# A change to a kernel

A Trainium2 kernel in raw Bass. Each change is traced through the code before it is run; then its result is given, and at the end why.

## The inputs

The reference program's inputs, by name, type and shape:

~~~text
x: float32 [16, 64, 256]
ctx_512: float32 [16, 64, 64]
L0_xattn_Wq: float32 [2048, 256]
L0_xattn_w_kc_q: float32 [16, 128, 192]
L0_xattn_w_kc_kv: float32 [16, 128, 64]
L0_xattn_W_qr: float32 [16, 192, 64]
L0_xattn_W_kr: float32 [16, 64, 64]
L0_xattn_Wo: float32 [256, 2048]
L0_ffn_router_w: float32 [16, 256]
L0_ffn_expert_bias: float32 [16]
L0_ffn_gate_proj: float32 [16, 256, 224]
L0_ffn_up_proj: float32 [16, 256, 224]
L0_ffn_down_proj: float32 [16, 224, 256]
~~~

## The kernel

This version passes the check below. Parts that the changes do not touch are left out, as marked.

~~~python
from contextlib import ExitStack
import numpy as np
# ... lines 3 to 8 stand in the diff
AX = mybir.AxisListType
P = 128
B, S, D = 16, 64, 256
L, DC = 64, 64
H, K, CQ, R = 16, 128, 192, 64
E, F, TOPK = 16, 224, 4
T = B * S // P
IC = D // P
# ... lines 17 to 24 stand in the diff
        def sem(name):
            return es.enter_context(nc.semaphore(name))
        X = sb("X", [P, T, D])
# ... lines 28 to 41 stand in the diff
        KCB = WORK[0:CQ - P, H * K:].rearrange("p (h k) -> p h k", h=H)
        STAGE = sb("STAGE", [P, 2 * H * D])
        WQ = STAGE[:, 0:H * D].rearrange("p (h i) -> p h i", h=H)
        WO = STAGE[:, H * D:].rearrange("p (h i) -> p h i", h=H)
        WD = STAGE[0:FH, :].rearrange("p (e c i) -> p e c i", e=E, c=2)
        KCKV = sb("KCKV", [P, H, DC])
# ... lines 48 to 56 stand in the diff
        MX = sb("MX", [P, 2, NP])
        SM = sb("SM", [P, 2, NP])
        RI = sb("RI", [P, 2, NP])
# ... lines 60 to 62 left out
        RSTD = sb("RSTD", [P, T])
        ST62 = sb("ST62", [P, 6])
        MV2 = sb("MV2", [P, 2])
# ... lines 66 to 78 stand in the diff
        I4F = sb("I4F", [P, TOPK])
        D4 = sb("D4", [P, TOPK])
# ... lines 81 to 89 stand in the diff
        ACT_T = CA[0:FH, :, :].rearrange("p h d -> p (h d)")[:, 0:4 * P].rearrange("p (b c n) -> p b c n", b=2, c=2)
        bank = [es.enter_context(nc.psum_tensor(f"bank{i}", [P, 512], F32)) for i in range(8)]
        ld = {n: sem(f"ld_{n}") for n in ("x", "kv", "const", "qr", "kc0", "kc1", "wq0", "wq1", "kckv", "wo0", "wo1",
                                          "router", "wgu", "wd")}
        absorb_done = sem("absorb_done")
        setup = sem("setup")
        ln_stats, ln_aggr, ln_eps, ln_rstd, ln_done = (sem(n) for n in ("ln_stats", "ln_aggr", "ln_eps", "ln_rstd", "ln_done"))
        ropa, ropb, ropc = sem("rope_cos"), sem("rope_sin"), sem("rope_done")
        xt_done, xt_evac = sem("xt_done"), sem("xt_evac")
        kvt_done, kvt_evac = sem("kvt_done"), sem("kvt_evac")
        c_done, c_evac = sem("c_done"), sem("c_evac")
        ek_done, ek_evac = sem("ek_done"), sem("ek_evac")
        m_done, m_evac = sem("m_done"), sem("m_evac")
        n_done, n_evac = sem("n_done"), sem("n_evac")
        g_done, g_evac_a, g_evac_v = sem("g_done"), sem("g_evac_act"), sem("g_evac_dve")
        s_done, max_done, sub_done, exp_done = sem("s_done"), sem("max_done"), sem("sub_done"), sem("exp_done")
        sum_done, rcp_done, norm_done = sem("sum_done"), sem("rcp_done"), sem("norm_done")
        pt_done, pt_evac = sem("pt_done"), sem("pt_evac")
        bd_ready = sem("bd_ready")
# ... lines 109 to 128 stand in the diff
                h = slice(8 * g, 8 * g + 8)
                sp.dma_start(KCA[:, h, :], kcqT_a[:, h, :]).then_inc(ld[f"kc{g}"], 16)
                sp.dma_start(KCB[:, h, :], kcqT_b[:, h, :]).then_inc(ld[f"kc{g}"], 16)
            for g in range(2):
                sp.dma_start(WQ[:, 8 * g:8 * g + 8, :], wq[:, 8 * g:8 * g + 8, :]).then_inc(ld[f"wq{g}"], 16)
            sp.dma_start(KCKV[:, :, :], kckv).then_inc(ld["kckv"], 16)
            for g in range(2):
# ... lines 136 to 156 stand in the diff
                gp.tensor_tensor(KT1[:, :, lo:lo + hd], KVD[:, :, src:src + hd],
                                 RS[:, lo:lo + hd].unsqueeze(1).to_broadcast([P, B, hd]), ALU.mult).then_inc(ropa, 1)
            gp.tensor_tensor(KR[:, :, :], KVD[:, :, :], RC[:, :].unsqueeze(1).to_broadcast([P, B, DC]),
                             ALU.mult).then_inc(ropa, 1)
            gp.wait_ge(ropa, 3)
            gp.tensor_tensor(KR[:, :, :], KR[:, :, :], KT1[:, :, :], ALU.add).then_inc(ropc, 1)
            gp.wait_ge(setup, 2)
# ... lines 164 to 169 stand in the diff
                gp.tensor_tensor(BD[:, :, :].rearrange("p b (c d) -> p b c d", c=2),
# ... lines 171 to 179 stand in the diff
            tile(0, first=True)
# ... lines 181 to 189 stand in the diff
                return act.activation(dst, src, ACT.Copy)
            for q in range(4):
                act.wait_ge(xt_done, q + 1)
                evac(XNT[:, :, 2 * q * P:(2 * q + 2) * P],
                     bank[q][:, :].rearrange("p (c n) -> p c n", c=IC)).then_inc(xt_evac, 1)
            for q in range(2):
                act.wait_ge(kvt_done, q + 1)
                evac(KVT[:, 8 * q:8 * q + 8, :],
                     bank[4 + q][:, :].rearrange("p (b l) -> p b l", b=8)).then_inc(kvt_evac, 1)
            for g in range(2):
                h = slice(8 * g, 8 * g + 8)
                act.wait_ge(c_done, g + 1)
                evac(CA[:, h, :], bank[g][:, :].rearrange("p (h d) -> p h d", h=8)).then_inc(c_evac, 1)
                evac(CB[:, h, :], bank[2 + g][0:CQ - P, :].rearrange("p (h d) -> p h d", h=8)).then_inc(c_evac, 1)
            for g in range(2):
                act.wait_ge(ek_done, g + 1)
                evac(EK[:, 8 * g:8 * g + 8, :],
                     bank[4 + g][:, :].rearrange("p (h d) -> p h d", h=8)).then_inc(ek_evac, 1)
            for g in range(4):
                act.wait_ge(m_done, g + 1)
                evac(M[:, :, 4 * g:4 * g + 4, :],
                     bank[6 + g % 2][:, :].rearrange("p (c h d) -> p c h d", c=IC, h=4)).then_inc(m_evac, 1)
# ... lines 212 to 218 stand in the diff
                    act.wait_ge(s_done, 2 * t)
                evac(GD[0:64, 4 * g:4 * g + 4, :, 0:64],
                     bank[g][0:64, :].rearrange("p (q b s) -> p q b s", q=4, b=2)).then_inc(g_evac_a, 1)
            def exp(t, b):
                act.wait_ge(sub_done, 2 * t + b + 1)
                act.activation(PR[:, b, :, :], PR[:, b, :, :], ACT.Exp).then_inc(exp_done, 1)
            def pt(t, b, first=False):
                act.wait_ge(pt_done, 2 * t + b + 1)
                if not first:
                    act.wait_ge(ctx_done, 2 * t + b - 1)
                evac(PT[:, b, :], bank[2 + b][:, :]).then_inc(pt_evac, 1)
# ... lines 230 to 236 stand in the diff
                act.wait_ge(rt, 6 * t + 2)
                act.activation(D4[:, :], D4[:, :], ACT.Exp, accum_out=S4[:, :]).then_inc(top_exp, 1)
            def tile(t, first=False, second=False, last=False):
                exp(t, 0)
                exp(t, 1)
                pt(t, 0, first)
                if not last:
                    g_half(t + 1, 0)
                pt(t, 1, first)
                if not last:
                    g_half(t + 1, 1)
                if not first:
                    xt2(t - 1, second)
                    top(t - 1)
# ... lines 251 to 253 left out
            tile(1, second=True)
            with act.Fori(2, T - 1) as t:
                tile(t)
# ... lines 257 to 279 stand in the diff
            for t in range(T):
                dve.bn_stats(ST6[:, t, :], X[:, t, :]).then_inc(ln_stats, 1)
# ... lines 282 to 285 left out
            dve.tensor_scalar(VE[:, :], MV[:, :, 1], EPS, None, ALU.add).then_inc(ln_eps, 1)
            dve.wait_ge(ln_rstd, 1)
# ... lines 288 to 294 stand in the diff
                    dve.wait_ge(s_done, 2 * t)
                dve.tensor_copy(GD[64:128, 4 * g:4 * g + 4, :, 64:128],
                                bank[g][64:128, :].rearrange("p (q b s) -> p q b s", q=4, b=2)).then_inc(g_evac_v, 1)
            def scores(t, b, first=False):
# ... lines 299 to 301 left out
                dve.tensor_reduce(MX[:, b, :], sc, AX.X, ALU.max).then_inc(max_done, 1)
# ... lines 303 to 305 left out
                dve.tensor_tensor(PR[:, b, :, :], sc, MX[:, b, :].unsqueeze(2).to_broadcast([P, NP, L]),
                                  ALU.subtract).then_inc(sub_done, 1)
            def norm(t, b):
                u = 2 * t + b
                dve.wait_ge(exp_done, u + 1)
                dve.tensor_reduce(SM[:, b, :], PR[:, b, :, :], AX.X, ALU.add).then_inc(sum_done, 1)
# ... lines 312 to 314 left out
                dve.tensor_tensor(PR[:, b, :, :], PR[:, b, :, :], RI[:, b, :].unsqueeze(2).to_broadcast([P, NP, L]),
                                  ALU.mult).then_inc(norm_done, 1)
            def latent(t, b, first=False):
                dve.wait_ge(ctx_done, 2 * t + b + 1)
                if not first:
                    dve.wait_ge(out_done, t)
# ... lines 321 to 327 stand in the diff
                xt = X[:, bass.ds(t, 1), :].rearrange("p a i -> p (a i)")
                dve.tensor_tensor(xt, bank[5][:, 0:D], xt, ALU.add).then_inc(x1_done, 1)
                wait_alone(x1_done, t + 1)
# ... lines 331 to 334 left out
                dve.tensor_scalar(VE2[:, :], MV2[:, 1:2], EPS, None, ALU.add).then_inc(l2_eps, 1)
            def norm2(t, first=False):
# ... lines 337 to 348 stand in the diff
                dve.tensor_scalar(D4[:, :], M8[:, 0:TOPK], M8[:, 0:1], None, ALU.subtract).then_inc(rt, 1)
                dve.max_index(I8[:, :], M8[:, :], LG[:, :]).then_inc(rt, 1)
# ... lines 351 to 370 stand in the diff
                    residual(t - 1)
                norm(t, 0)
                norm(t, 1)
                if not first:
                    norm2(t - 1, second)
                if not last:
                    g_half(t + 1, 0)
# ... lines 378 to 423 stand in the diff
            for g in range(2):
                pe.wait_ge(xt_evac, 4)
# ... lines 426 to 429 left out
                last.then_inc(c_done, 1)
# ... lines 431 to 488 left out
                last.then_inc(s_done, 1)
            def transposed(t, b):
# ... lines 491 to 497 stand in the diff
                pe.wait_ge(bd_ready, t + 1)
                if not first or b:
                    pe.wait_ge(ctx_evac, 2 * t + b)
                pe.matmul(bank[4][:, :], BD[:, b, :], PT[:, b, :], start=True, stop=True).then_inc(ctx_done, 1)
# ... lines 502 to 508 stand in the diff
            def route(t, first=False):
                pe.wait_ge(l2_done, t + 1)
# ... lines 511 to 527 stand in the diff
                    project(t - 1, second)
                transposed(t, 0)
                if not last:
                    queries(t + 1, 0)
                attend(t, 0, first)
                transposed(t, 1)
                if not first:
                    route(t - 1, second)
                if not last:
# ... lines 537 to 591 stand in the diff
    from concourse.bass_utils import run_bass_kernel_spmd
    a = {k: np.asarray(v) for k, v in inputs.items()}
# ... lines 594 to 597 left out
    inv = (np.float32(1.0) / np.float32(10000.0) ** (np.arange(0, DC, 2, dtype=np.float32) / np.float32(DC))).astype(np.float32)
    ang = np.arange(L, dtype=np.float32)[:, None] * inv[None, :]
# ... lines 600 to 611 stand in the diff
        "kcqT_b": w("w_kc_q").transpose(2, 0, 1)[P:],
        "wq": w("Wq").reshape(H, K, D).transpose(1, 0, 2),
        "kckv": w("w_kc_kv").transpose(1, 0, 2),
        "woT": w("Wo").reshape(D, H, K).transpose(2, 1, 0),
        "rwT": f("router_w").reshape(E, IC, P).transpose(2, 1, 0),
# ... lines 617 to 630 stand in the diff
~~~

## The check

Each version is built for the chip and then run in the instruction-level simulator with its race detector on. The run must end, and the outputs must be finite and agree with the reference within bounds. A version can fail by a data race, a semaphore race, a deadlock, NaN or inf, wrong values, a read of memory that it has not written, or a refusal by the build. The simulator fills memory that was never written with NaN and refuses most reads of bytes that still belong to an earlier tile.

## Change 1, to the kernel above

~~~diff
--- before.py
+++ after.py
@@ -3,6 +3,8 @@
 import concourse.bass as bass
 from concourse import mybir
 F32 = mybir.dt.float32
+F16 = mybir.dt.float16
+I32 = mybir.dt.int32
 U32 = mybir.dt.uint32
 ALU = mybir.AluOpType
 ACT = mybir.ActivationFunctionType
@@ -17,8 +19,14 @@
 FH = F // 2
 NP = H // 2
 EPS = 1e-5
-def build(nc, x, ctxd, rope_c, rope_s, wqrT, wkrT, kcqT_a, kcqT_b, wq, kckv, woT,
-          rwT, bias, wgu, wd, ident, half, iota, out):
+XR = D + E
+NT = (B * S * TOPK - E) // P + E
+UN = 4
+NG = -(-NT // UN)
+NOWHERE = 8192
+C_IDN, C_ROPE_C, C_ROPE_S, C_HALF, C_IOTA, C_STEP, C_BELOW, C_G, C_TRI, C_END = (
+    int(v) for v in np.cumsum([0, P, DC, DC, 2, P, T, E * E, 1, P]))
+def build(nc, x, ctxd, const, wqrT, wkrT, kcqT_a, kcqT_b, wq, kckv, woT, rwT, bias, wgu, wd, out):
     with ExitStack() as es:
         def sb(name, shape, dt=F32):
             return es.enter_context(nc.sbuf_tensor(name, shape, dt))
@@ -28,14 +36,20 @@
         XN = sb("XN", [P, T, D])
         XNT = sb("XNT", [P, IC, T * P])
         KVD = sb("KVD", [P, B, DC])
-        RC = sb("RC", [P, DC])
-        RS = sb("RS", [P, DC])
-        HALF = sb("HALF", [P, 2])
+        CN = sb("CN", [P, C_END])
+        IDN = CN[:, C_IDN:C_IDN + P]
+        RC = CN[:, C_ROPE_C:C_ROPE_C + DC]
+        RS = CN[:, C_ROPE_S:C_ROPE_S + DC]
+        HALF = CN[:, C_HALF:C_HALF + 2]
+        IOTA = CN[:, C_IOTA:C_IOTA + E]
+        STEP = CN[:, C_STEP:C_STEP + T]
+        BELOW = CN[:, C_BELOW:C_BELOW + E * E].rearrange("p (e f) -> p e f", e=E)
+        GCOL = CN[:, C_G:C_G + 1]
         KR = sb("KR", [P, B, DC])
-        KT1 = sb("KT1", [P, B, DC])
         KVT = sb("KVT", [P, B, L])
         BD = sb("BD", [P, 2, P])
-        WQR = sb("WQR", [R, H, CQ])
+        QREG = sb("QREG", [P, H * CQ])
+        WQR = QREG[0:R, :].rearrange("p (h q) -> p h q", h=H)
         WKR = sb("WKR", [R, H, DC])
         WORK = sb("WORK", [P, 2 * H * K])
         KCA = WORK[:, 0:H * K].rearrange("p (h k) -> p h k", h=H)
@@ -48,9 +62,10 @@
         CA = sb("CA", [P, H, DC])
         CB = sb("CB", [CQ - P, H, DC])
         EK = sb("EK", [P, H, DC])
+        KT1 = EK
         M = sb("M", [P, IC, H, DC])
         N = sb("N", [P, NP, D])
-        GD = sb("GD", [P, NP, 2, P])
+        GD = QREG[:, 0:NP * 2 * P].rearrange("p (q b n) -> p q b n", q=NP, b=2)
         PR = WORK[:, 0:1024].rearrange("p (b q l) -> p b q l", b=2, q=NP)
         PT = WORK[:, 1024:2048].rearrange("p (b n) -> p b n", b=2)
         CT = WORK[:, 2048:3072].rearrange("p (q n) -> p q n", q=NP)
@@ -66,13 +81,11 @@
         VE2 = sb("VE2", [P, 1])
         RSTD2 = sb("RSTD2", [P, 1])
         MH = sb("MH", [P, 1])
-        XN2 = sb("XN2", [P, D])
-        XN2T = XN[:, :, :].rearrange("p t i -> p (t i)").rearrange("p (c n) -> p c n", c=IC)
+        XE = sb("XE", [P, XR])
+        XN2 = XE[:, 0:D]
         XN2C = sb("XN2C", [P, IC, P])
         RW = sb("RW", [P, IC, E])
         BI = sb("BI", [P, E])
-        IDN = sb("IDN", [P, P])
-        IOTA = sb("IOTA", [P, E])
         LG = sb("LG", [P, E])
         M8 = sb("M8", [P, 8])
         I8 = sb("I8", [P, 8], U32)
@@ -81,9 +94,38 @@
         W4 = sb("W4", [P, TOPK])
         S4 = sb("S4", [P, 1])
         R4 = sb("R4", [P, 1])
-        OH = sb("OH", [P, E, TOPK])
-        OW = sb("OW", [P, E, TOPK])
-        WT = sb("WT", [P, T, E])
+        OH = sb("OH", [P, TOPK, E])
+        OW = sb("OW", [P, TOPK, E])
+        MT = sb("MT", [P, E], F16)
+        IOTAH = sb("IOTAH", [P, P], F16)
+        TRI = sb("TRI", [P, P], F16)
+        ONES = sb("ONES", [P, P], F16)
+        RUN = sb("RUN", [P, E])
+        RK = sb("RK", [P, E])
+        RK4 = sb("RK4", [P, TOPK])
+        RI4 = sb("RI4", [P, TOPK], I32)
+        J4 = sb("J4", [P, TOPK], I32)
+        S4I = sb("S4I", [P, TOPK], I32)
+        S4F = sb("S4F", [P, TOPK])
+        EJ4 = sb("EJ4", [P, TOPK])
+        TOK = sb("TOK", [P, 1])
+        OHS = sb("OHS", [P, TOPK, P], F16)
+        VEJ = sb("VEJ", [P, TOPK, P], F16)
+        CMP = sb("CMP", [P, E, T])
+        TE = sb("TE", [P, E])
+        CUM = sb("CUM", [P, E, E])
+        CI = sb("CI", [P, E])
+        FL = sb("FL", [P, 2, E])
+        EG = sb("EG", [P, 4])
+        TAB = sb("TAB", [1, 2, P], I32)
+        INVF = sb("INVF", [P, P + 1])
+        INVZ = sb("INVZ", [P, P + 1])
+        SLOT = sb("SLOT", [P, P + 1, 2], U32)
+        IDX = sb("IDX", [P, UN, 2], U32)
+        XG = XN[:, 0:5, :].rearrange("p t i -> p (t i)")[:, 0:UN * XR].rearrange("p (u i) -> p u i", u=UN)
+        XGT = XN[:, 5:7, :].rearrange("p t (c n) -> p t c n", c=IC)
+        YW = sb("YW", [P, 2, D])
+        ZERO = sb("ZERO", [P, D])
         WGU = sb("WGU", [P, E, IC, 2 * F])
         SG = WORK[:, 3072:3072 + 2 * F].rearrange("p (b f) -> p b f", b=2)
         AC = WORK[:, 3584:3584 + 2 * F].rearrange("p (b f) -> p b f", b=2)
@@ -109,20 +151,27 @@
         ctx_done, ctx_evac = sem("ctx_done"), sem("ctx_evac")
         out_done, x1_done = sem("out_done"), sem("x1_done")
         l2_stats, l2_aggr, l2_eps, l2_rstd, l2_done = (sem(n) for n in ("l2_stats", "l2_aggr", "l2_eps", "l2_rstd", "l2_done"))
-        xt2_done, xt2_evac, xt2_kept = sem("xt2_done"), sem("xt2_evac"), sem("xt2_kept")
+        xt2_done, xt2_evac = sem("xt2_done"), sem("xt2_evac")
+        ej_done, tok_done, rk_read = sem("ej_done"), sem("tok_done"), sem("rk_read")
         lg_done, lg_read, rt = sem("lg_done"), sem("lg_read"), sem("router_step")
         top_exp, xtra, wt_done = sem("top_exp"), sem("weights_step"), sem("weights_done")
+        casts, mt_done, rk_done, rk = sem("casts"), sem("mt_done"), sem("rk_done"), sem("rank_step")
+        ohs_done, inv_done, tb, tab_done, tab_ready = sem("ohs_done"), sem("inv_done"), sem("table_step"), sem("tab_done"), sem("tab_ready")
+        slots_ready, row_stored, x1_stored, zeroed = sem("slots_ready"), sem("row_stored"), sem("x1_stored"), sem("zeroed")
+        idx_ready, gathered = sem("idx_ready"), [sem(f"gathered{k}") for k in range(UN)]
+        xg_done, xg_evac = sem("xg_done"), sem("xg_evac")
+        scaled, added, merged = sem("scaled"), [sem("added_even"), sem("added_odd")], sem("merged")
         gu_done, silu_done, act_done = sem("gu_done"), sem("silu_done"), sem("act_done")
         at_done, at_evac = sem("at_done"), sem("at_evac")
-        y_done, y_added = sem("y_done"), sem("y_added")
-        stored = sem("stored")
+        y_done = sem("y_done")
+        rows = nc.dram_tensor("rows", (B * S, XR), F32, kind="Internal").ap()
+        odd = nc.dram_tensor("odd", (B * S, D), F32, kind="Internal").ap()
         block = es.enter_context(nc.Block())
         @block.sync
         def _(sp):
             sp.dma_start(X[:, :, :], x).then_inc(ld["x"], 16)
             sp.dma_start(KVD[:, :, :], ctxd).then_inc(ld["kv"], 16)
-            for dst, src in ((RC, rope_c), (RS, rope_s), (IDN, ident), (HALF, half)):
-                sp.dma_start(dst[:, :], src).then_inc(ld["const"], 16)
+            sp.dma_start(CN[:, :], const).then_inc(ld["const"], 16)
             sp.dma_start(WQR[:, :, :], wqrT).then_inc(ld["qr"], 16)
             sp.dma_start(WKR[:, :, :], wkrT).then_inc(ld["qr"], 16)
             for g in range(2):
@@ -136,21 +185,25 @@
                 sp.dma_start(WO[:, 8 * g:8 * g + 8, :], woT[:, 8 * g:8 * g + 8, :]).then_inc(ld[f"wo{g}"], 16)
             for dst, src in ((RW, rwT),):
                 sp.dma_start(dst[:, :, :], src).then_inc(ld["router"], 16)
-            for dst, src in ((BI, bias), (IOTA, iota)):
-                sp.dma_start(dst[:, :], src).then_inc(ld["router"], 16)
+            sp.dma_start(BI[:, :], bias).then_inc(ld["router"], 16)
             sp.dma_start(WGU[:, :, :, :], wgu).then_inc(ld["wgu"], 16)
             sp.wait_ge(m_done, 4)
             sp.wait_ge(n_done, 4)
             sp.dma_start(WD, wd).then_inc(ld["wd"], 16)
-            sp.wait_ge(y_added, E * T)
-            sp.dma_start(out, X[:, :, :]).then_inc(stored, 16)
-            sp.wait_ge(stored, 16)
+            sp.wait_ge(setup, 3)
+            sp.dma_start(odd.rearrange("(t p) i -> p t i", p=P), ZERO[:, :].unsqueeze(1).to_broadcast([P, T, D])).then_inc(zeroed, 16)
+            with sp.Fori(0, T) as t:
+                sp.wait_ge(x1_done, t + 1)
+                sp.dma_start(out[bass.ts(t, P), :], X[:, bass.ds(t, 1), :].rearrange("p a i -> p (a i)")).then_inc(x1_stored, 16)
+                sp.wait_ge(wt_done, t + 1)
+                sp.wait_ge(l2_done, t + 1)
+                sp.dma_start(rows[bass.ts(t, P), :], XE[:, :]).then_inc(row_stored, 16)
         @block.gpsimd
         def _(gp):
             gp.memset(MH[:, :], -0.5).then_inc(setup, 1)
-            gp.memset(GD[:, :, :, :], 0.0).then_inc(setup, 1)
+            gp.memset(ZERO[:, :], 0.0).then_inc(setup, 1)
             gp.wait_ge(ld["kv"], 16)
-            gp.wait_ge(ld["const"], 64)
+            gp.wait_ge(ld["const"], 16)
             hd = DC // 2
             for lo in (0, hd):
                 src = hd - lo
@@ -164,6 +217,8 @@
             gp.wait_ge(ln_eps, 1)
             gp.tensor_tensor(RSTD[:, :], VE[:, :], MH[:, :].to_broadcast([P, T]), ALU.pow).then_inc(ln_rstd, 1)
             gp.wait_ge(ropc, 1)
+            gp.wait_ge(c_done, 2)
+            gp.memset(GD[:, :, :, :], 0.0).then_inc(setup, 1)
             def tile(t, first=False):
                 if not first:
                     gp.wait_ge(ctx_done, 2 * t)
@@ -171,9 +226,6 @@
                                  KR[:, bass.ds(2 * t, 2), :].unsqueeze(2).to_broadcast([P, 2, 2, DC]),
                                  HALF[:, :].unsqueeze(1).unsqueeze(3).to_broadcast([P, 2, 2, DC]),
                                  ALU.mult).then_inc(bd_ready, 1)
-            def keep(t):
-                gp.wait_ge(xt2_evac, t + 1)
-                gp.tensor_copy(XN2T[:, :, bass.ts(t, P)], XN2C[:, :, :]).then_inc(xt2_kept, 1)
             def rstd2(t):
                 gp.wait_ge(l2_eps, t + 1)
                 gp.tensor_tensor(RSTD2[:, :], VE2[:, :], MH[:, :], ALU.pow).then_inc(l2_rstd, 1)
@@ -181,9 +233,44 @@
             with gp.Fori(1, T) as t:
                 tile(t)
                 rstd2(t - 1)
-                keep(t - 1)
             rstd2(T - 1)
-            keep(T - 1)
+            gp.wait_ge(row_stored, 16 * T)
+            gp.wait_ge(x1_stored, 16 * T)
+            gp.wait_ge(zeroed, 16)
+            def value(n):
+                return n if isinstance(n, int) else gp.to_reg(n)
+            def gather(n, k):
+                n = value(n)
+                gp.wait_ge(zeroed, 16)
+                gp.wait_ge(idx_ready, n)
+                gp.indirect_dma_start(out=XG[:, k, :], out_offset=None, in_=rows,
+                                      in_offset=bass.IndirectOffsetOnAxis(ap=IDX[:, k, 0:1], axis=0)).then_inc(gathered[k], 16)
+            def add(g, n, k, first=False):
+                g1, n = value(g + 1), value(n)
+                gp.wait_ge(zeroed, 16)
+                gp.wait_ge(scaled, g1)
+                if not first:
+                    gp.wait_ge(added[k % 2], n)
+                gp.indirect_dma_start(out=out if k % 2 == 0 else odd,
+                                      out_offset=bass.IndirectOffsetOnAxis(ap=IDX[:, k, 1:2], axis=0),
+                                      in_=YW[:, k % 2, :], in_offset=None, bounds_check=B * S - 1, oob_is_err=False,
+                                      compute_op=ALU.add).then_inc(added[k % 2], 16)
+            for k in range(UN - 1):
+                gather(k + 1, k)
+            def body(q, first=False, last=False):
+                for k in range(UN):
+                    if k == 0 or not last:
+                        gather(UN * q + k + UN, (k + UN - 1) % UN)
+                    add(UN * q + k, 32 * q + 16 * (k // 2), k, first and k < 2)
+            body(0, first=True)
+            with gp.Fori(1, NG - 1) as q:
+                body(q)
+            body(NG - 1, last=True)
+            for k in range(2):
+                gp.wait_ge(added[k], 16 * NG * UN // 2)
+            gp.dma_start(out.rearrange("(t p) i -> p t i", p=P), odd.rearrange("(t p) i -> p t i", p=P),
+                         accum_op=ALU.add).then_inc(merged, 16)
+            gp.wait_ge(merged, 16)
         @block.scalar
         def _(act):
             def evac(dst, src):
@@ -212,7 +299,7 @@
             for j in range(4):
                 act.wait_ge(n_done, j + 1)
                 evac(N[:, 2 * j:2 * j + 2, :], bank[j][:, :].rearrange("p (h o) -> p h o", h=2)).then_inc(n_evac, 1)
-            act.wait_ge(setup, 2)
+            act.wait_ge(setup, 3)
             def g_half(t, g, first=False):
                 act.wait_ge(g_done, 2 * t + g + 1)
                 if not first:
@@ -230,7 +317,6 @@
             def xt2(t, first=False):
                 act.wait_ge(xt2_done, t + 1)
                 if not first:
-                    act.wait_ge(xt2_kept, t)
                     act.wait_ge(lg_done, t)
                 evac(XN2C[:, :, :], bank[6][:, 0:IC * P].rearrange("p (c n) -> p c n", c=IC)).then_inc(xt2_evac, 1)
             def top(t):
@@ -257,23 +343,45 @@
             tile(T - 1, last=True)
             xt2(T - 1)
             top(T - 1)
-            def expert(e, first=False):
-                for t in range(T + 1):
-                    if t < T:
-                        act.wait_ge(gu_done, T * e + t + 1)
-                        if not first or t >= 2:
-                            act.wait_ge(act_done, T * e + t - 1)
-                        act.activation(SG[:, t % 2, :], bank[t % 2][:, 0:F], ACT.Silu).then_inc(silu_done, 1)
-                    if t > 0:
-                        u = t - 1
-                        act.wait_ge(at_done, T * e + u + 1)
-                        if not first or u >= 2:
-                            act.wait_ge(y_done, T * e + u - 1)
-                        evac(ACT_T[:, u % 2, :, :],
-                             bank[2 + u % 2][0:FH, 0:2 * P].rearrange("p (c n) -> p c n", c=2)).then_inc(at_evac, 1)
-            expert(0, True)
-            with act.Fori(1, E) as e:
-                expert(e)
+            act.wait_ge(tab_ready, 1)
+            act.wait_ge(slots_ready, 1)
+            def index(col, k):
+                act.activation(IDX[:, k, :], SLOT[:, bass.ds(col, 1), :].rearrange("p a i -> p (a i)"), ACT.Copy).then_inc(idx_ready, 1)
+            def column(g):
+                return act.value_load(TAB[0:1, 1:2, bass.ds(g, 1)].rearrange("p a b -> p (a b)"), min_val=0, max_val=P)
+            for k in range(UN - 1):
+                index(column(k), k)
+            def rows_t(g, k, n, first=False):
+                act.wait_ge(xg_done, g + 1)
+                if not first or k >= 2:
+                    act.wait_ge(gu_done, g - 1)
+                evac(XGT[:, k % 2, :, :], bank[k % 2][:, 0:IC * P].rearrange("p (c n) -> p c n", c=IC)).then_inc(xg_evac, 1)
+            def silu(g, k, first=False):
+                act.wait_ge(gu_done, g + 1)
+                if not first or k >= 2:
+                    act.wait_ge(act_done, g - 1)
+                act.activation(SG[:, k % 2, :], bank[2 + k % 2][:, 0:F], ACT.Silu).then_inc(silu_done, 1)
+            def act_t(g, k, first=False):
+                act.wait_ge(at_done, g + 1)
+                if not first or k >= 2:
+                    act.wait_ge(y_done, g - 1)
+                evac(ACT_T[:, k % 2, :, :], bank[4 + k % 2][0:FH, 0:2 * P].rearrange("p (c n) -> p c n", c=2)).then_inc(at_evac, 1)
+            def body(q, first=False, last=False):
+                for k in range(UN):
+                    g = UN * q + k
+                    if k == 0 or not last:
+                        m = (k + UN - 1) % UN
+                        col = column(g + UN - 1)
+                        if not first or k > 0:
+                            act.wait_ge(added[m % 2], 32 * q + 16 * ((k + 1) // 2))
+                        index(col, m)
+                    rows_t(g, k, 0, first)
+                    silu(g, k, first)
+                    act_t(g, k, first)
+            body(0, first=True)
+            with act.Fori(1, NG - 1) as q:
+                body(q)
+            body(NG - 1, last=True)
         @block.vector
         def _(dve):
             dve.wait_ge(ld["x"], 16)
@@ -288,7 +396,7 @@
             for t in range(T):
                 dve.tensor_scalar(XN[:, t, :], X[:, t, :], MV[:, t, 0:1], RSTD[:, t:t + 1],
                                   ALU.subtract, ALU.mult).then_inc(ln_done, 1)
-            dve.wait_ge(setup, 2)
+            dve.wait_ge(setup, 3)
             def g_half(t, g, first=False):
                 dve.wait_ge(g_done, 2 * t + g + 1)
                 if not first:
@@ -321,7 +429,7 @@
                 dve.tensor_copy(CT[:, :, 64 * b:64 * b + 64],
                                 bank[4][:, :].rearrange("p (q s) -> p q s", q=NP)).then_inc(ctx_evac, 1)
             def wait_alone(s, n):
-                dve.wait_ge(setup, 2)
+                dve.wait_ge(setup, 3)
                 dve.wait_ge(s, n)
             def residual(t):
                 dve.wait_ge(out_done, t + 1)
@@ -337,12 +445,13 @@
                 dve.wait_ge(l2_rstd, t + 1)
                 if not first:
                     dve.wait_ge(xt2_done, t)
+                    dve.wait_ge(row_stored, 16 * t)
                 xt = X[:, bass.ds(t, 1), :].rearrange("p a i -> p (a i)")
                 dve.tensor_scalar(XN2[:, :], xt, MV2[:, 0:1], RSTD2[:, :], ALU.subtract, ALU.mult).then_inc(l2_done, 1)
             def router(t):
                 r = 6 * t
                 dve.wait_ge(lg_done, t + 1)
-                dve.tensor_tensor(LG[:, :], bank[7][:, 0:E], BI[:, :], ALU.add).then_inc(lg_read, 1)
+                dve.tensor_tensor(LG[:, :], bank[5][:, 0:E], BI[:, :], ALU.add).then_inc(lg_read, 1)
                 wait_alone(lg_read, t + 1)
                 dve.max(M8[:, :], LG[:, :]).then_inc(rt, 1)
                 dve.wait_ge(rt, r + 1)
@@ -351,20 +460,51 @@
                 dve.wait_ge(rt, r + 3)
                 dve.tensor_copy(I4F[:, :], I8[:, 0:TOPK]).then_inc(rt, 1)
                 dve.wait_ge(rt, r + 4)
-                dve.tensor_tensor(OH[:, :, :], IOTA[:, :].unsqueeze(2).to_broadcast([P, E, TOPK]),
-                                  I4F[:, :].unsqueeze(1).to_broadcast([P, E, TOPK]), ALU.is_equal).then_inc(rt, 1)
+                dve.tensor_tensor(OH[:, :, :], IOTA.unsqueeze(1).to_broadcast([P, TOPK, E]),
+                                  I4F[:, :].unsqueeze(2).to_broadcast([P, TOPK, E]), ALU.is_equal).then_inc(rt, 1)
+                dve.wait_ge(rt, r + 5)
+                with nc.allow_low_precision(reason="a sum of at most one 1 is exact"):
+                    dve.tensor_reduce(MT[:, :], OH[:, :, :].rearrange("p k e -> p e k"), AX.X, ALU.add).then_inc(mt_done, 1)
                 dve.wait_ge(top_exp, t + 1)
                 dve.reciprocal(R4[:, :], S4[:, :]).then_inc(rt, 1)
                 dve.wait_ge(rt, r + 6)
                 dve.tensor_scalar(W4[:, :], D4[:, :], R4[:, :], None, ALU.mult).then_inc(xtra, 1)
                 dve.wait_ge(xtra, 2 * t + 1)
-                dve.tensor_tensor(OW[:, :, :], OH[:, :, :], W4[:, :].unsqueeze(1).to_broadcast([P, E, TOPK]),
+                dve.tensor_tensor(OW[:, :, :], OH[:, :, :], W4[:, :].unsqueeze(2).to_broadcast([P, TOPK, E]),
                                   ALU.mult).then_inc(xtra, 1)
                 dve.wait_ge(xtra, 2 * t + 2)
-                dve.tensor_reduce(WT[:, bass.ds(t, 1), :].rearrange("p a e -> p (a e)"), OW[:, :, :], AX.X,
-                                  ALU.add).then_inc(wt_done, 1)
+                dve.tensor_reduce(XE[:, D:XR], OW[:, :, :].rearrange("p k e -> p e k"), AX.X, ALU.add).then_inc(wt_done, 1)
                 dve.wait_ge(wt_done, t + 1)
-            def tile(t, first=False, second=False, last=False):
+            def rank(t, first=False):
+                r = 7 * t
+                dve.wait_ge(rk_done, t + 1)
+                dve.tensor_tensor(RK[:, :], bank[5][:, 256:256 + E], RUN[:, :], ALU.add).then_inc(rk, 1)
+                dve.wait_ge(rk, r + 1)
+                dve.tensor_tensor(RUN[:, :], bank[5][:, 256 + E:256 + 2 * E], RUN[:, :], ALU.add).then_inc(rk_read, 1)
+                dve.tensor_tensor(OW[:, :, :], OH[:, :, :], RK[:, :].unsqueeze(1).to_broadcast([P, TOPK, E]),
+                                  ALU.mult).then_inc(rk, 1)
+                dve.wait_ge(rk, r + 2)
+                dve.tensor_reduce(RK4[:, :], OW[:, :, :], AX.X, ALU.add).then_inc(rk, 1)
+                dve.wait_ge(rk, r + 3)
+                dve.tensor_copy(RI4[:, :], RK4[:, :]).then_inc(rk, 1)
+                dve.wait_ge(rk, r + 4)
+                dve.tensor_scalar(J4[:, :], RI4[:, :], 7, None, ALU.arith_shift_right).then_inc(rk, 1)
+                dve.tensor_scalar(S4I[:, :], RI4[:, :], P - 1, None, ALU.bitwise_and).then_inc(rk, 1)
+                dve.wait_ge(rk, r + 6)
+                dve.tensor_copy(S4F[:, :], S4I[:, :]).then_inc(rk, 1)
+                dve.scalar_tensor_tensor(EJ4[:, :], I4F[:, :], float(T), J4[:, :], ALU.mult, ALU.add).then_inc(ej_done, 1)
+                dve.wait_ge(rk, r + 7)
+                if not first:
+                    dve.wait_ge(inv_done, t)
+                for k in range(TOPK):
+                    dve.tensor_scalar(OHS[:, k, :], IOTAH[:, :], S4F[:, k:k + 1], None, ALU.is_equal).then_inc(ohs_done, 1)
+                dve.wait_ge(ej_done, t + 1)
+                for k in range(TOPK):
+                    dve.tensor_scalar(VEJ[:, k, :], IOTAH[:, :], EJ4[:, k:k + 1], TOK[:, :],
+                                      ALU.is_equal, ALU.mult).then_inc(ohs_done, 1)
+                dve.wait_ge(ohs_done, 8 * t + 8)
+                dve.tensor_scalar(TOK[:, :], TOK[:, :], float(P), None, ALU.add).then_inc(tok_done, 1)
+            def tile(t, first=False, second=False, last=False, third=False):
                 scores(t, 0, first)
                 scores(t, 1, first)
                 if not first:
@@ -378,46 +518,86 @@
                 latent(t, 0, first)
                 if not last:
                     g_half(t + 1, 1)
+                if not (first or second):
+                    rank(t - 2, third)
                 if not first:
                     router(t - 1)
                 latent(t, 1, first)
-            dve.wait_ge(ld["router"], 48)
+            dve.tensor_copy(IOTAH[:, :], CN[:, C_IOTA:C_IOTA + P]).then_inc(casts, 1)
+            dve.tensor_copy(TRI[:, :], CN[:, C_TRI:C_TRI + P]).then_inc(casts, 1)
+            dve.memset(ONES[:, :], 1.0).then_inc(casts, 1)
+            dve.memset(RUN[:, :], 0.0).then_inc(casts, 1)
+            dve.memset(INVF[:, P:P + 1], 0.0).then_inc(casts, 1)
+            dve.tensor_scalar(TOK[:, :], GCOL, 1.0, None, ALU.add).then_inc(casts, 1)
+            dve.wait_ge(casts, 6)
+            dve.wait_ge(ld["router"], 32)
             g_half(0, 0, True)
             g_half(0, 1, True)
             tile(0, first=True)
             tile(1, second=True)
-            with dve.Fori(2, T - 1) as t:
+            tile(2, third=True)
+            with dve.Fori(3, T - 1) as t:
                 tile(t)
             tile(T - 1, last=True)
             residual(T - 1)
             norm2(T - 1)
+            rank(T - 2)
             router(T - 1)
-            def expert(e, first=False):
-                for t in range(T + 2):
-                    if t < T:
-                        dve.wait_ge(silu_done, T * e + t + 1)
-                        if not first or t >= 2:
-                            dve.wait_ge(at_done, T * e + t - 1)
-                        dve.tensor_tensor(AC[:, t % 2, :], SG[:, t % 2, :], bank[t % 2][:, F:2 * F], ALU.mult).then_inc(act_done, 1)
-                    if t > 1:
-                        u = t - 2
-                        dve.wait_ge(y_done, T * e + u + 1)
-                        if not first:
-                            dve.wait_ge(y_added, T * (e - 1) + u + 1)
-                        dve.scalar_tensor_tensor(X[:, u, :], bank[4 + u % 2][:, 0:D],
-                                                 WT[:, u, bass.ds(e, 1)] if not first else WT[:, u, 0:1],
-                                                 X[:, u, :], ALU.mult, ALU.add).then_inc(y_added, 1)
-            expert(0, True)
-            with dve.Fori(1, E) as e:
-                expert(e)
+            rank(T - 1)
+            dve.wait_ge(rk_read, T)
+            steps = [0]
+            def table(ins):
+                steps[0] += 1
+                ins.then_inc(tb, 1)
+                dve.wait_ge(tb, steps[0])
+            table(dve.tensor_tensor(CMP[:, :, :], RUN[:, :].unsqueeze(2).to_broadcast([P, E, T]),
+                                    STEP.unsqueeze(1).to_broadcast([P, E, T]), ALU.is_gt))
+            table(dve.tensor_reduce(TE[:, :], CMP[:, :, :], AX.X, ALU.add))
+            table(dve.tensor_tensor(CUM[:, :, :], TE[:, :].unsqueeze(1).to_broadcast([P, E, E]), BELOW, ALU.mult))
+            table(dve.tensor_reduce(CI[:, :], CUM[:, :, :], AX.X, ALU.add))
+            table(dve.tensor_tensor(CI[:, :], CI[:, :], TE[:, :], ALU.add))
+            table(dve.tensor_scalar(FL[:, 0, :], CI[:, :], GCOL, None, ALU.is_le))
+            table(dve.tensor_tensor(FL[:, 1, :], FL[:, 0, :], TE[:, :], ALU.mult))
+            table(dve.tensor_reduce(EG[:, 0:2], FL[:, :, :], AX.X, ALU.add))
+            table(dve.scalar_tensor_tensor(EG[:, 2:3], EG[:, 0:1], float(T), EG[:, 1:2], ALU.mult, ALU.subtract))
+            table(dve.tensor_scalar(EG[:, 3:4], EG[:, 2:3], GCOL, float(P), ALU.add, ALU.min))
+            table(dve.tensor_scalar(EG[:, 2:3], EG[:, 0:1], float(E - 1), None, ALU.min))
+            dve.wait_ge(tab_done, 1)
+            dve.tensor_copy(TAB[:, :, :], bank[6][0:1, 0:2 * P].rearrange("p (a n) -> p a n", a=2)).then_inc(tab_ready, 1)
+            dve.wait_ge(inv_done, T)
+            table(dve.tensor_copy(INVF[:, 0:P], bank[7][:, 0:P]))
+            table(dve.tensor_scalar(INVZ[:, :], INVF[:, :], 0.0, float(NOWHERE), ALU.is_equal, ALU.mult))
+            table(dve.tensor_scalar(SLOT[:, :, 0], INVF[:, :], -1.0, 0.0, ALU.add, ALU.max))
+            dve.scalar_tensor_tensor(SLOT[:, :, 1], INVF[:, :], -1.0, INVZ[:, :], ALU.add, ALU.add).then_inc(slots_ready, 1)
+            def product(g, k, first=False):
+                dve.wait_ge(silu_done, g + 1)
+                if not first or k >= 2:
+                    dve.wait_ge(at_done, g - 1)
+                dve.tensor_tensor(AC[:, k % 2, :], SG[:, k % 2, :], bank[2 + k % 2][:, F:2 * F], ALU.mult).then_inc(act_done, 1)
+            def weigh(g, k, n, first=False):
+                e = dve.value_load(TAB[0:1, 0:1, bass.ds(g, 1)].rearrange("p a b -> p (a b)"), min_val=0, max_val=E - 1)
+                dve.wait_ge(y_done, g + 1)
+                if not first:
+                    dve.wait_ge(added[k % 2], n)
+                dve.tensor_scalar(YW[:, k % 2, :], bank[6 + k % 2][:, 0:D], XG[:, k, bass.ds(D + e, 1)], None, ALU.mult).then_inc(scaled, 1)
+            def body(q, first=False, last=False):
+                for k in range(UN):
+                    g = UN * q + k
+                    product(g, k, first)
+                    weigh(g, k, 32 * q + 16 * (k // 2), first and k < 2)
+            dve.wait_ge(tab_ready, 1)
+            body(0, first=True)
+            with dve.Fori(1, NG - 1) as q:
+                body(q)
+            body(NG - 1, last=True)
         @block.tensor
         def _(pe):
-            pe.wait_ge(ld["const"], 64)
+            pe.wait_ge(ld["const"], 16)
             for t in range(T):
                 pe.wait_ge(ln_done, t + 1)
                 for c in range(IC):
                     last = pe.transpose(bank[t // 2][:, c * 2 * P + (t % 2) * P:c * 2 * P + (t % 2 + 1) * P],
-                                        XN[:, t, c * P:(c + 1) * P], IDN[:, :])
+                                        XN[:, t, c * P:(c + 1) * P], IDN)
                 if t % 2:
                     last.then_inc(xt_done, 1)
             pe.wait_ge(ld["qr"], 32)
@@ -491,7 +671,7 @@
                 pe.wait_ge(norm_done, 2 * t + b + 1)
                 for j in range(4):
                     last = pe.transpose(bank[2 + b][:, j * P:(j + 1) * P],
-                                        PR[:, b, 2 * j:2 * j + 2, :].rearrange("p q l -> p (q l)"), IDN[:, :])
+                                        PR[:, b, 2 * j:2 * j + 2, :].rearrange("p q l -> p (q l)"), IDN)
                 last.then_inc(pt_done, 1)
             def attend(t, b, first=False):
                 pe.wait_ge(pt_evac, 2 * t + b + 1)
@@ -502,7 +682,7 @@
             def project(t, first=False):
                 pe.wait_ge(ctx_evac, 2 * t + 2)
                 if not first:
-                    pe.wait_ge(x1_done, t)
+                    pe.wait_ge(rk_read, t)
                 for q in range(NP):
                     last = pe.matmul(bank[5][:, 0:D], CT[:, q, :], N[:, q, :], start=(q == 0), stop=(q == NP - 1))
                 last.then_inc(out_done, 1)
@@ -511,17 +691,27 @@
                 if not first:
                     pe.wait_ge(xt2_evac, t)
                 for c in range(IC):
-                    last = pe.transpose(bank[6][:, c * P:(c + 1) * P], XN2[:, c * P:(c + 1) * P], IDN[:, :])
+                    last = pe.transpose(bank[6][:, c * P:(c + 1) * P], XN2[:, c * P:(c + 1) * P], IDN)
                 last.then_inc(xt2_done, 1)
             def logits(t, first=False):
                 pe.wait_ge(xt2_evac, t + 1)
                 if not first:
                     pe.wait_ge(lg_read, t)
                 for c in range(IC):
-                    last = pe.matmul(bank[7][:, 0:E], XN2C[:, c, :], RW[:, c, :],
+                    last = pe.matmul(bank[5][:, 0:E], XN2C[:, c, :], RW[:, c, :],
                                      start=(c == 0), stop=(c == IC - 1))
                 last.then_inc(lg_done, 1)
-            def tile(t, first=False, second=False, last=False):
+            def ranks(t):
+                pe.wait_ge(mt_done, t + 1)
+                pe.matmul(bank[5][:, 256:256 + E], TRI[:, :], MT[:, :], start=True, stop=True)
+                pe.matmul(bank[5][:, 256 + E:256 + 2 * E], ONES[:, :], MT[:, :], start=True, stop=True).then_inc(rk_done, 1)
+            def invert(t, first=False, last=False):
+                pe.wait_ge(ohs_done, 8 * t + 8)
+                for k in range(TOPK):
+                    m = pe.matmul(bank[7][:, 0:P], OHS[:, k, :], VEJ[:, k, :], start=(first and k == 0),
+                                  stop=(last and k == TOPK - 1))
+                m.then_inc(inv_done, 1)
+            def tile(t, first=False, second=False, last=False, third=False):
                 scores(t, 0, first)
                 scores(t, 1, first)
                 if not first:
@@ -537,55 +727,79 @@
                     queries(t + 1, 1)
                 if not first:
                     logits(t - 1, second)
+                if not (first or second):
+                    invert(t - 2, third)
                 attend(t, 1, first)
+                if not first:
+                    ranks(t - 1)
             pe.wait_ge(m_evac, 4)
             pe.wait_ge(n_evac, 4)
-            pe.wait_ge(ld["router"], 48)
+            pe.wait_ge(ld["router"], 32)
             queries(0, 0, True)
             queries(0, 1, True)
             tile(0, first=True)
             tile(1, second=True)
-            with pe.Fori(2, T - 1) as t:
+            tile(2, third=True)
+            with pe.Fori(3, T - 1) as t:
                 tile(t)
             tile(T - 1, last=True)
             project(T - 1)
             route(T - 1)
             logits(T - 1)
+            invert(T - 2)
+            ranks(T - 1)
+            invert(T - 1, last=True)
+            pe.wait_ge(tb, 11)
+            pe.matmul(bank[6][0:1, 0:P], EG[:, 2:3], IDN, start=True, stop=True)
+            pe.matmul(bank[6][0:1, P:2 * P], EG[:, 3:4], IDN, start=True, stop=True).then_inc(tab_done, 1)
+            pe.wait_ge(tab_ready, 1)
             pe.wait_ge(ld["wgu"], 16)
             pe.wait_ge(ld["wd"], 16)
-            pe.wait_ge(xt2_kept, T)
-            def expert(e, first=False):
-                for t in range(T + 2):
-                    if t < T:
-                        if not first or t >= 2:
-                            pe.wait_ge(act_done, T * e + t - 1)
-                        for c in range(IC):
-                            w = WGU[:, 0, c, :] if first else WGU[:, bass.ds(e, 1), c, :].rearrange("p a f -> p (a f)")
-                            last = pe.matmul(bank[t % 2][:, 0:2 * F], XN2T[:, c, t * P:(t + 1) * P], w,
-                                             start=(c == 0), stop=(c == IC - 1))
-                        last.then_inc(gu_done, 1)
-                    if 1 <= t <= T:
-                        u = t - 1
-                        pe.wait_ge(act_done, T * e + u + 1)
-                        if not first or u >= 2:
-                            pe.wait_ge(at_evac, T * e + u - 1)
-                        for c in range(2):
-                            last = pe.transpose(bank[2 + u % 2][0:FH, c * P:(c + 1) * P],
-                                                AC[:, u % 2, c * FH:(c + 1) * FH], IDN[:, :])
-                        last.then_inc(at_done, 1)
-                    if t > 1:
-                        u = t - 2
-                        pe.wait_ge(at_evac, T * e + u + 1)
-                        if not first or u >= 2:
-                            pe.wait_ge(y_added, T * e + u - 1)
-                        for c in range(2):
-                            w = WD[:, 0, c, :] if first else WD[:, bass.ds(e, 1), c, :].rearrange("p a f -> p (a f)")
-                            last = pe.matmul(bank[4 + u % 2][:, 0:D], ACT_T[:, u % 2, c, :], w,
-                                             start=(c == 0), stop=(c == 1))
-                        last.then_inc(y_done, 1)
-            expert(0, True)
-            with pe.Fori(1, E) as e:
-                expert(e)
+            def turn(g, k, n, first=False):
+                pe.wait_ge(gathered[k], n)
+                if not first or k >= 2:
+                    pe.wait_ge(xg_evac, g - 1)
+                for c in range(IC):
+                    last = pe.transpose(bank[k % 2][:, c * P:(c + 1) * P], XG[:, k, c * P:(c + 1) * P], IDN)
+                last.then_inc(xg_done, 1)
+            def gate_up(g, k, e, first=False):
+                pe.wait_ge(xg_evac, g + 1)
+                if not first or k >= 2:
+                    pe.wait_ge(act_done, g - 1)
+                for c in range(IC):
+                    last = pe.matmul(bank[2 + k % 2][:, 0:2 * F], XGT[:, k % 2, c, :],
+                                     WGU[:, bass.ds(e, 1), c, :].rearrange("p a f -> p (a f)"),
+                                     start=(c == 0), stop=(c == IC - 1))
+                last.then_inc(gu_done, 1)
+            def turn_act(g, k, first=False):
+                pe.wait_ge(act_done, g + 1)
+                if not first or k >= 2:
+                    pe.wait_ge(at_evac, g - 1)
+                for c in range(2):
+                    last = pe.transpose(bank[4 + k % 2][0:FH, c * P:(c + 1) * P], AC[:, k % 2, c * FH:(c + 1) * FH], IDN)
+                last.then_inc(at_done, 1)
+            def down(g, k, e, first=False):
+                pe.wait_ge(at_evac, g + 1)
+                if not first or k >= 2:
+                    pe.wait_ge(scaled, g - 1)
+                for c in range(2):
+                    last = pe.matmul(bank[6 + k % 2][:, 0:D], ACT_T[:, k % 2, c, :],
+                                     WD[:, bass.ds(e, 1), c, :].rearrange("p a f -> p (a f)"),
+                                     start=(c == 0), stop=(c == 1))
+                last.then_inc(y_done, 1)
+            def body(q, first=False, last=False):
+                es_ = [pe.value_load(TAB[0:1, 0:1, bass.ds(UN * q + k, 1)].rearrange("p a b -> p (a b)"), min_val=0, max_val=E - 1)
+                       for k in range(UN)]
+                for k in range(UN):
+                    g = UN * q + k
+                    turn(g, k, 16 * q + 16, first)
+                    gate_up(g, k, es_[k], first)
+                    turn_act(g, k, first)
+                    down(g, k, es_[k], first)
+            body(0, first=True)
+            with pe.Fori(1, NG - 1) as q:
+                body(q)
+            body(NG - 1, last=True)
 _OUT = ((B, S, D), "float32")
 def kernel(**inputs):
     import concourse.bacc as bacc
@@ -600,12 +814,19 @@
     cos = np.repeat(np.cos(ang), 2, axis=-1).astype(np.float32)
     sin = np.repeat(np.sin(ang), 2, axis=-1).astype(np.float32)
     sin[:, :DC // 2] *= -1.0
+    below = np.tril(np.ones((E, E), np.float32), -1)
+    ahead = np.triu(np.ones((P, P), np.float32), 1)
+    const = np.concatenate([np.eye(P, dtype=np.float32), np.concatenate([cos, cos]), np.concatenate([sin, sin]),
+                            np.repeat(np.eye(2, dtype=np.float32), P // 2, axis=0),
+                            np.tile(np.arange(P, dtype=np.float32), (P, 1)),
+                            np.tile(np.arange(T, dtype=np.float32) * P, (P, 1)),
+                            np.tile(below.reshape(1, E * E), (P, 1)),
+                            np.arange(P, dtype=np.float32).reshape(P, 1), ahead], axis=1)
     kvd = a["ctx_512"].transpose(1, 0, 2)
     arrays = {
         "x": a["x"].reshape(T, P, D).transpose(1, 0, 2),
         "ctxd": np.concatenate([kvd, kvd], axis=0),
-        "rope_c": np.concatenate([cos, cos], axis=0),
-        "rope_s": np.concatenate([sin, sin], axis=0),
+        "const": const,
         "wqrT": w("W_qr").transpose(2, 0, 1),
         "wkrT": w("W_kr").transpose(2, 0, 1),
         "kcqT_a": w("w_kc_q").transpose(2, 0, 1)[:P],
@@ -617,14 +838,11 @@
         "bias": np.concatenate([f("expert_bias").reshape(1, E)] * P, axis=0),
         "wgu": np.concatenate([f("gate_proj"), f("up_proj")], axis=2).reshape(E, IC, P, 2 * F).transpose(2, 0, 1, 3),
         "wd": f("down_proj").reshape(E, 2, FH, D).transpose(2, 0, 1, 3),
-        "ident": np.eye(P, dtype=np.float32),
-        "half": np.repeat(np.eye(2, dtype=np.float32), P // 2, axis=0),
-        "iota": np.concatenate([np.arange(E, dtype=np.float32).reshape(1, E)] * P, axis=0),
     }
     arrays = {k: np.ascontiguousarray(v) for k, v in arrays.items()}
     nc = bacc.Bacc("TRN2", target_bir_lowering=False, num_devices=1)
     args = [nc.dram_tensor(k, v.shape, mybir.dt.from_np(v.dtype), kind="ExternalInput").ap() for k, v in arrays.items()]
-    res = nc.dram_tensor("out", (P, T, D), F32, kind="ExternalOutput").ap()
+    res = nc.dram_tensor("out", (B * S, D), F32, kind="ExternalOutput").ap()
     build(nc, *args, res)
     r = run_bass_kernel_spmd(nc, [arrays], core_ids=[0])
-    return r.results[0]["out"].transpose(1, 0, 2).reshape(B, S, D)
+    return r.results[0]["out"].reshape(B, S, D)
~~~

### Trace

1. The diff, hunk by hunk.
 - Constants: XR=272, NT=4080//128+16=47, UN=4, NG=12; the offsets end at C_END=779. `build` takes one `const`.
 - Buffers: CN replaces RC, RS, HALF, IDN and IOTA; WQR and GD share QREG; KT1 aliases EK; XE replaces XN2; routing, slot and table tiles are new; XG and XGT reuse XN.
 - Semaphores: xt2_kept, y_added and stored go; rk_read, rk, row_stored, added and others come. DRAM `rows` and `odd` are new.
 - SP: stores X to `out` and XE to `rows` per tile, and zeroes `odd`.
 - GpSimd: the GD memset moves behind c_done; gathers and accumulating scatters are added.
 - ACT: index columns and an expert loop over 48 tiles.
 - DVE: logits are read from bank 5, `rank` is new, then table building and the weighting of outputs.
 - PE: `project` waits on rk_read; `ranks`, `invert` and a new expert loop are added.
 - Host: `const` is assembled, and `out` becomes (1024, 256).

2. Do the constant columns agree? The cumulative offsets are 0,128,192,256,258,386,394,650,651,779. The host concatenates widths 128,64,64,2,128,8,256,1,128, the same order and total. PE and GpSimd both wait for ld["const"] 16, matching the single DMA. Closed.

3. Does SBUF still hold everything? In bytes per partition: X, XN, XNT 24576; KVD 4096; CN 3116; KR, KVT 8192; BD 1024; QREG 12288; WKR 4096; WORK 16384; STAGE 32768; KCKV, CA, CB, EK 16384; M, N 16384; the attention and layer-norm smalls about 556 (three declarations are left out, taken as ST6, MV and VE); XE and XN2C 2112; RW through R4 376; OH and OW 512; MT, IOTAH, TRI and ONES 800; RUN through TOK 228; OHS and VEJ 2048; CMP through EG 1808; TAB 1024; INVF, INVZ and SLOT 2064; IDX 32; YW and ZERO 3072; WGU 57344. The sum is about 211284. The Trainium skill's SBUF page gives 224 KiB less 16 KiB of scratch, about 208 KiB. About 1500 bytes remain, room for small padding.

4. Can the GD memset hurt WQR, or hang? `gp.wait_ge(c_done, 2)` precedes the memset, and c_done comes from the products reading WQR. The count reaches 3 through MH, ZERO, GD; ACT, DVE and SP wait for 3. The products need xt_evac 4, which ACT supplies before its own setup wait, and the DVE layer norm precedes its setup wait. No loop there.

5. Is KT1 over EK ordered? The rope reads of KT1 end at ropc, and ACT fills EK after ek_done. Whether PE waits for ropc before the ek products stands in left-out lines, so no finding rests on it.

6. Is XE safe between tiles? norm2(t) waits `row_stored, 16 * t`. SP issues row t only after wt_done t+1 and l2_done t+1, so one row store is in flight at a time. The weights go to `XE[:, D:XR]` in router(t), later on DVE than norm2(t). Row t-1 needs router(t-1), which DVE runs a tile before norm2(t). Closed, for the tiles that get that far.

7. Step counters of `rank`: rk rises at RK, OW, RK4, RI4, J4, S4I, S4F, seven per call, matching `r = 7 * t`. rt still rises six per router. MT of tile t is rewritten only after the preceding rank's `rk_done` wait. These counts agree.

8. Bank 5 now holds project output in columns 0 to 255, logits in 0 to 15 and ranks in 256 to 287. The reuse guard in `project` changed from x1_done to `pe.wait_ge(rk_read, t)`. rk_read rises only at `dve.tensor_tensor(RUN[:, :], ...).then_inc(rk_read, 1)` inside `rank`, so rk_read = j+1 after rank(j). Does DVE reach that rank before anything that depends on the project?
 - tile(0, first): PE has no project; DVE has no residual and no rank.
 - tile(1, second): PE runs project(0, True), without the rk_read wait, and out_done becomes 1. DVE runs residual(0), satisfied by out_done 1, then norm2(0) and router(0). `if not (first or second)` skips rank. PE ends with ranks(0), giving rk_done 1. rk_read is still 0.
 - tile(2, third): PE calls project(1, second) with second=False, so it stands at `pe.wait_ge(rk_read, 1)`. That needs rank(0).
 - DVE tile(2): scores(2,0), scores(2,1), then residual(1), whose first line is `dve.wait_ge(out_done, t + 1)`, that is out_done >= 2. `rank(t - 2, third)`, rank(0), stands after norm, norm2, g_half and latent in the same tile.
 - out_done 2 comes only from `last.then_inc(out_done, 1)` at the end of project(1), behind the rk_read wait.

9. Could another path break the cycle? rk_read has no other increment and out_done has no other producer. The scores of tile 2 precede project(1) on PE, so DVE passes them. The Trainium skill's PSUM page calls the VectorE queue strict FIFO and says matmuls start and complete in program order; semaphore waits stand in each engine's own instruction stream. DVE cannot run rank(0) ahead of residual(1), and PE cannot run project(1)'s matmuls ahead of its wait. The ring is: PE waits on rk_read 1, DVE on out_done 2, each owed by the other after its wait.

10. Would the steady state form the same ring? At tile 5, project(4) needs rk_read 4, hence rank(3), which DVE runs in tile(5) after residual(4), which needs out_done 5 from project(4). At tile(T-1)=7, project(6) needs rank(5), placed after residual(6). The tail repeats it: DVE runs residual(7), norm2(7), then rank(6), while project(7) needs rk_read 7. So it is no edge effect of the `third` flag.

11. The expert loop, briefly. Gather slot 3 is refilled at k=0 of each body; columns reach 47 and TAB has 128. added[k%2] rises 32 per body of four, agreeing with `32 * q + 16 * (k // 2)`. XG has 4*272=1088 of 1280 words and XGT lies in XN[:,5:7], disjoint. `out` is scattered into only after x1_stored 128. All of this lies beyond tile 2.

12. Weighing. The rk_read and out_done ring is met at tile 2 on every schedule, before routing tables, gathers or scatters. The unseen rope order and the tight memory are possibilities only. The expected end is a hang: PE at project(1), DVE at residual(1), the other engines starving behind them.

Verdict before the run: it deadlocks (chance of passing: 3 in 100).

### Result

The version deadlocked.

~~~text
DeadlockException: Deadlock detected!
simulate(): machine quiescent with 42 timeline(s) still parked — deadlock:
  core 0 I-138: parked on SemWait { wait: SyncWait { sync_type: semaphore, id: 155, ant_name: Some("l2_eps"), wait_mode: sem_ge_reg, wait_value: None, wait_reg: Some("Pool_Pool___fori_122_i_snap_125") }, receive_overhead_ns: 35 }
  core 0 I-2112: parked on SemWait { wait: SyncWait { sync_type: semaphore, id: 162, ant_name: Some("rk_read"), wait_mode: sem_ge_imm, wait_value: Some(1), wait_reg: None }, receive_overhead_ns: 29 }
  core 0 I-3056: parked on SemWait { wait: SyncWait { sync_type: semaphore, id: 152, ant_name: Some("x1_done"), wait_mode: sem_ge_reg, wait_value: None, wait_reg: Some("SP_tmp_79") }, receive_overhead_ns: 0 }
[cut]
~~~

## Trying a fix

Steps 8 to 10 found this ring. I-2112 is parked on `rk_read` with wait_value 1, the wait of `project(1)`; I-138 on `l2_eps` and I-3056 on `x1_done` starve behind `residual(1)`. The rest is cut. This repair runs `rank(t - 2)` ahead of `residual(t - 1)`, tail included; weakening the wait would expose bank 5.

~~~diff
--- before.py
+++ after.py
@@ -508,4 +508,6 @@
                 scores(t, 0, first)
                 scores(t, 1, first)
+                if not (first or second):
+                    rank(t - 2, third)
                 if not first:
                     residual(t - 1)
@@ -519,6 +521,4 @@
                 if not last:
                     g_half(t + 1, 1)
-                if not (first or second):
-                    rank(t - 2, third)
                 if not first:
                     router(t - 1)
@@ -540,7 +540,7 @@
                 tile(t)
             tile(T - 1, last=True)
+            rank(T - 2)
             residual(T - 1)
             norm2(T - 1)
-            rank(T - 2)
             router(T - 1)
             rank(T - 1)
~~~

`rank(t - 2)` needs only `ranks(t - 2)` and `invert(t - 3)`, both issued by PE in its preceding tile, so `project(t - 1)` gets its count before `residual(t - 1)` waits. OH and I4F still hold tile t-2, and the per-call counts stay. The move also keeps the rank reads of bank 5 ahead of `logits(t - 1)`. The main risk is a second fault in the expert loop, which has not run yet. Chance of passing: 77 in 100.

The patched version passed the check.

The pass confirms that the ring is gone and that the code behind it, routing tables, gathers and scatters included, holds in the simulator; the patched version was not run on a chip. It cures the fault: `rk_read` still guards bank 5. With that guard kept, `residual(t - 1)` could never finish before the `rk_read` increment in `rank(t - 2)`. With `rank(t - 2)` moved ahead of `g_half(t + 1, 1)`, the rank sums could also share another bank, with a reuse guard there, and `project(t)` could wait for `lg_read` at t instead. The loop and tail moves were not tested apart.

## Why change 1 failed

The deciding rule is in the code: each engine runs its own instructions in order, so a wait is lost when its count stands behind the waiter's own result. Before the change `project(t)` waited for `x1_done` at t, which `residual(t - 1)` had given a DVE tile earlier. A chip would hang as well (not run): the Trainium skill's page on debugging hangs names unsatisfiable semaphore waits as a cause.

The trace in hindsight. Step 8 decided it, step 9 ruled out another producer, and step 10 rightly placed the same ring in the steady state and the tail, which is why the patch also reorders the tail. The SBUF total of 211284 bytes recounts, as do seven `rk` and six `rt` increments. Step 3 assumed three left-out declarations, and step 5 left the rope order open; a build that reached the simulator settles that the space fits, while the pass of the patched version settles for the simulator that the `KT1` alias is ordered. The counts of step 11, beyond the reach of the first run, are borne out by that pass. The trace named no second fault, and the run showed none.

To carry over. When a reuse guard moves to a new semaphore, find the increment that completes the awaited count in its producer's stream. Check that this increment does not stand behind a wait for the result of the very instance that the guard holds back; standing behind an earlier instance is fine.
